# A change to a kernel

A Trainium2 kernel in raw Bass. Each change is traced through the code before it is run; then its result is given, and at the end why.

## The inputs

From the reference program:

~~~python
kernel_name = 'mk_decoder_postln_d2_seqx_r8_714a7e'
~~~

The reference program's inputs, by name, type and shape:

~~~text
x: float32 [8, 128, 256]
ctx_2048: float32 [8, 128, 256]
fside_S2_0: float32 [128]
L0_attn_w_qkv: float32 [256, 6144]
L0_attn_w_o: float32 [2048, 256]
L0_xattn_ssm_kernel: float32 [16, 256]
L0_xattn_D: float32 [16]
L0_ffn_gate: float32 [256, 32]
L0_ffn_gate_up_proj: float32 [32, 256, 192]
L0_ffn_down_proj: float32 [32, 96, 256]
L1_attn_wq: float32 [256, 256]
L1_attn_wk: float32 [64, 256]
L1_attn_wv: float32 [64, 256]
L1_attn_wo: float32 [256, 256]
L1_xattn_k: float32 [16, 256]
L1_ffn_Wg: float32 [704, 256]
L1_ffn_Wu: float32 [704, 256]
L1_ffn_Wd: float32 [256, 704]
L1_ffn_Wr: float32 [8, 256]
L1_ffn_Ag: float32 [8, 16, 256]
L1_ffn_Bg: float32 [8, 704, 16]
L1_ffn_Au: float32 [8, 16, 256]
L1_ffn_Bu: float32 [8, 704, 16]
L1_ffn_Ad: float32 [8, 16, 704]
L1_ffn_Bd: float32 [8, 256, 16]
~~~

## The kernel

This version passes the check below. Parts that the changes do not touch are left out, as marked.

~~~python
from contextlib import ExitStack
import concourse.bass as bass
from concourse import mybir
F32 = mybir.dt.float32
F32R = mybir.dt.float32r
BF16 = mybir.dt.bfloat16
U32 = mybir.dt.uint32
ALU = mybir.AluOpType
ACT = mybir.ActivationFunctionType
AX = mybir.AxisListType.X
P = 128
B, S, D = 8, 128, 256
DK = D // P
TOK = B * S
HALF = TOK // 2
EPS = 1e-5
NH, DH = 16, 128
CH, CI = 16, 8
NE0, TOP0, INTER = 32, 4, 96
NB0 = NE0 * INTER // P
NQ, NKV, HD = 32, 8, 8
REP = NQ // NKV
# ... lines 23 to 26 left out
ARENA = 16 * TOK
SHARED = ARENA - 4 * TOK - P
# ... lines 29 to 38 left out
R_GATE, R_WR, R_AG, R_AU = 0, NE0, NE0 + NE1, NE0 + NE1 + P
R_COLS = R_AU + P
Q_W, Q_WS, K_W, K_WS, V_W, O_W = 0, D, 2 * D, 3 * D, 4 * D, 4 * D + NKV * HD
Q_COLS = O_W + D
C_ID, C_COS, C_SIN, C_CAUSAL, C_HQ = 0, P, 2 * P, 3 * P, 4 * P
C_GROUP = C_HQ + REP
C_IOTA = C_GROUP + NKV // 2
CONST_COLS = C_IOTA + NE0
GATE, UP = (2, 0), (3, 1)
def count(value):
# ... lines 49 to 54 stand in the diff
    with eng.Fori(1, n // 2 - 1) as i:
        body(2 * i, 0)
        body(2 * i + 1, 1)
    body(n - 2, 0)
    body(n - 1, 1)
def decoder_layers(nc, x_nat, x_t, ctx_t, w_attn0, wo_attn0, toep0, skip0, w_res, w_moe, w_down0, sel3, w_attn1, toep1, bias1,
                   w_ffn1, w_low, sel_low, w_bd, consts, out):
    with ExitStack() as ctx:
        def sb(name, shape, dt=F32):
            return ctx.enter_context(nc.sbuf_tensor(name, shape, dt))
        def sem(name):
            return ctx.enter_context(nc.semaphore(name))
        bank = ctx.enter_context(nc.psum_tensor("bank", [P, 8, 512], F32))
        xN = sb("xN", [P, B, D])
        rN = sb("rN", [P, B, D])
        xT = sb("xT", [P, DK, TOK])
        xTh = sb("xTh", [P, DK, TOK], F32R)
        xTl = sb("xTl", [P, DK, TOK], F32R)
        cst = sb("cst", [P, CONST_COLS])
        wres = sb("wres", [P, DK, R_COLS])
# ... lines 75 to 88 left out
        ident = cst[:, C_ID:C_ID + P]
# ... lines 90 to 104 left out
        with ExitStack() as last_stage:
# ... lines 106 to 110 left out
            with ExitStack() as stacking:
                ahl = stacking.enter_context(nc.sbuf_tensor("ahl", [P, 2, 2, HALF], F32R))
                selp = stacking.enter_context(nc.sbuf_tensor("selp", [P, NE1, 2, P], F32R))
            HF = sb_last("HF", [P, 2, 6, 512])
            wd1 = sb_last("wd1", [P, FB, D])
# ... lines 116 to 122 stand in the diff
            VTch = sb_first("VTch", [P, TOK])
            VTcl = sb_first("VTcl", [P, TOK])
        arena = sb("arena", [P, ARENA])
        cT = sb("cT", [P, DK, B, S])
        wq1 = sb("wq1", [P, DK, Q_COLS])
        cut = [0]
        limit = [SHARED]
        def take(cols, fresh=False):
            if fresh:
                cut[0] = 0
            a = arena[:, cut[0]:cut[0] + cols]
            cut[0] += cols
            assert cut[0] <= limit[0]
            return a
# ... lines 137 to 141 left out
        outh = sb("outh", [P, 2, D], F32R)
        outl = sb("outl", [P, 2, D], F32R)
# ... lines 144 to 151 left out
        bx1v = take(2 * TOK).rearrange("p (l b s) -> p l b s", l=2, b=B)
        skr = take(2 * B * CH).rearrange("p (l n) -> p l n", l=2)
        toep = sb("toep", [P, 4, D])
        dskip = sb("dskip", [P, CH])
# ... lines 156 to 162 stand in the diff
        hit = take(B * NE0).rearrange("p (b e) -> p b e", b=B)
        rw = take(B * NE0).rearrange("p (b e) -> p b e", b=B)
        rwT = sb("rwT", [P, TOK], BF16)
# ... lines 166 to 173 stand in the diff
        limit[0] = ARENA - 4 * TOK
        TC = take(4 * TOK, True).rearrange("p (w r b t) -> p w r b t", w=2, r=2, b=B)
        TS = take(4 * TOK).rearrange("p (w r b t) -> p w r b t", w=2, r=2, b=B)
        ke = take(4 * 512).rearrange("p (s q t) -> p s q t", s=4, q=REP)
# ... lines 178 to 192 left out
        sel_in = sem("sel_in")
# ... lines 194 to 196 left out
        w_split = sem("w_split")
# ... lines 198 to 214 left out
        wo_split = sem("wo_split")
        hh_done = sem("hh_done")
        hl_done = sem("hl_done")
        out0_done = sem("out0_done")
        out0_banks = sem("out0_banks")
# ... lines 220 to 225 left out
        xt_high = sem("xt_high")
        xt_psum = sem("xt_psum")
        xt_act = sem("xt_act")
        xt_hl = sem("xt_hl")
# ... lines 230 to 236 left out
        bx1_done = sem("bx1_done")
        bx1v_done = sem("bx1v_done")
# ... lines 239 to 244 stand in the diff
        rwt_psum = sem("rwt_psum")
        rwt_done = sem("rwt_done")
        g_done = sem("g_done")
        u_done = sem("u_done")
        r_done = sem("r_done")
        silu_done = sem("silu_done")
        gu_done = sem("gu_done")
        h_done = sem("h_done")
        down_done = sem("down_done")
        qkv_psum = sem("qkv_psum")
        rope_done = sem("rope_done")
# ... lines 256 to 259 left out
        rot_done = sem("rot_done")
# ... lines 261 to 311 left out
        const_conv = sem("const_conv")
# ... lines 313 to 321 left out
        def _(sp):
# ... lines 323 to 400 left out
            for j, done in ((1, ln_x0), (0, ln_x1)):
                sp.wait_ge(done, 6 * B // 2)
                half = slice(j * B // 2, (j + 1) * B // 2)
# ... lines 404 to 406 left out
        def _(pool):
            def split_attn0(h, slot):
                pool.wait_ge(ring_in[slot], 8 * (h - slot) + 16)
                pool.wait_ge(proj_done, count(6 * (h - 1)))
# ... lines 411 to 416 left out
                pool.tensor_tensor(ringl[:, slot, :], ring[:, slot, 0:A_WO], ringh[:, slot, :].bitcast(F32),
                                   ALU.subtract).then_inc(w_split, 1)
# ... lines 419 to 423 left out
            def split_moe(n, slot):
                pool.wait_ge(ring_in[slot], 8 * (NH + n - slot) + 16)
                if isinstance(n, int) and n < 2:
                    pool.wait_ge(proj_done, 6 * NH)
                else:
                    pool.wait_ge(u_done, count(2 * (n - 1)))
                settle(pool, pool_settled)
                pool.tensor_copy(ringh[:, slot, 0:C_DOWN], ring[:, slot, 0:C_DOWN]).then_inc(hi_done, 1)
                pool.wait_ge(hi_done, NH + n)
                pool.tensor_tensor(ringl[:, slot, 0:C_DOWN], ring[:, slot, 0:C_DOWN],
                                   ringh[:, slot, 0:C_DOWN].bitcast(F32), ALU.subtract).then_inc(w_split, 1)
            def conv_products(layer, h, slot, left, right):
                pool.wait_ge(conv_done, count(2 * (CH * layer + h - 1)))
                for m in range(DK):
# ... lines 438 to 440 left out
                    pool.tensor_tensor(o, a, c, ALU.mult).then_inc(kv_done, 1)
# ... lines 442 to 450 left out
            pool.wait_ge(out0_banks, 4)
# ... lines 452 to 455 left out
            split_moe(0, 0)
            split_moe(1, 1)
            pool.wait_ge(wq1_in, 16)
# ... lines 459 to 472 stand in the diff
            ins.then_inc(ag_hi, 1)
            pool.wait_ge(ag_hi, 1)
            for k in range(DK):
                ins = pool.tensor_tensor(agl[:, k, :], wres[:, k, R_AG:R_AG + 2 * P], agh[:, k, :].bitcast(F32),
                                         ALU.subtract)
# ... lines 478 to 505 stand in the diff
            pool.wait_ge(bias1_in, 16)
            bb = bias_bc[:].unsqueeze(1).broadcast_to([P, B, S])
            for m in range(DK):
                ins = pool.tensor_tensor(bx1[:, m, :, :], cT[:, m, :, :], bb, ALU.mult)
            ins.then_inc(bx1_done, 1)
            pool.wait_ge(xt_act, 16)
# ... lines 512 to 529 left out
            def split_ffn1(f, slot):
                pool.wait_ge(ring_in[slot], 8 * (NH + NB0 + f - slot) + 16)
# ... lines 532 to 534 left out
                pool.wait_ge(hi_done, NH + NB0 + f)
                pool.tensor_tensor(ringl[:, slot, 0:F_BASE], ring[:, slot, 0:F_BASE],
                                   ringh[:, slot, 0:F_BASE].bitcast(F32), ALU.subtract).then_inc(w_split, 1)
# ... lines 538 to 566 left out
        def _(act):
            act.wait_ge(ring_in[0], 16)
            act.activation(ringh[:, 0, :], ring[:, 0, 0:A_WO], ACT.Copy).then_inc(hi_first, 1)
            def evac_q(h, slot, j):
                act.wait_ge(proj_done, 6 * h + 1 + j)
                act.wait_ge(s_done, count(2 * (h - 1)))
                act.activation(QT[:, slot, j * HALF:(j + 1) * HALF], bank[:, j, :], ACT.Copy)\
                    .then_inc(act_evac, 1)
            def evac_v(h, slot, j):
                act.wait_ge(proj_done, 6 * h + 5 + j)
                act.wait_ge(vc_done, count(2 * (h - 1)))
                act.activation(VT[:, slot, j * HALF:(j + 1) * HALF], bank[:, j, :], ACT.Copy)\
                    .then_inc(act_evac, 1)
            def exps(h, j):
                act.wait_ge(nmax_done, 2 * h + j + 1)
                act.wait_ge(el_done, count(2 * (h - 1) + j + 1))
# ... lines 583 to 586 left out
            def high_e(h, j):
                act.wait_ge(en_done, 2 * h + j + 1)
                act.wait_ge(csum_done, count(2 * (h - 1) + j + 1))
                half = slice(j * HALF, (j + 1) * HALF)
                act.activation(Eh[:, half], E[:, half], ACT.Copy).then_inc(eh_done, 1)
            def high_v(h, j):
                act.wait_ge(vc_done, 2 * h + j + 1)
                act.wait_ge(out0_done, h)
                half = slice(j * HALF, (j + 1) * HALF)
                act.activation(VTch[:, half], VTc[:, half], ACT.Copy).then_inc(vh_done, 1)
            def high_out(n, slot, used, at):
                act.wait_ge(outring_in[slot], 8 * (n - slot) + 16)
                act.wait_ge(used, at)
                act.activation(outh[:, slot, :], outring[:, slot, :], ACT.Copy).then_inc(wo_hi, 1)
# ... lines 601 to 616 left out
            for j in range(2):
                evac_q(0, 0, j)
# ... lines 619 to 630 stand in the diff
                    act.activation(xN[:, b, :], rN[:, b, :], ACT.Identity, bias=shift[:, i:i + 1],
                                   scale=rstd[:, b:b + 1]).then_inc(ln_x0, 1)
# ... lines 633 to 645 stand in the diff
                act.activation(diag[:, h % 4, :], ident, ACT.Identity, scale=dskip[:, h:h + 1]).then_inc(diag_done, 1)
            act.wait_ge(skip0_in, 16)
            act.wait_ge(const_in, 16)
            for h in range(4):
                skip_diagonal(h)
            norm_and_turn(0)
# ... lines 652 to 675 stand in the diff
                    act.wait_ge(weighed, t // 4 - 1)
                act.activation(PT[:, t % 8, :], bank[:, 6 + t % 2, :], ACT.Copy).then_inc(turned_out, 1)
            def evac_y(n):
# ... lines 679 to 681 left out
                act.activation(SF[:, n % 2, :], bank[:, 4, :], ACT.Copy).then_inc(y_evac, 1)
# ... lines 683 to 693 left out
            for n, (k, j) in enumerate(((0, 0), (1, 0), (0, 1), (1, 1))):
                act.wait_ge(y_psum, n + 1)
                act.activation(yT[:, k, 4 * j:4 * j + 4, :], bank[:, 2 * k + j, :].rearrange("p (b t) -> p b t", b=4),
                               ACT.Copy).then_inc(yt_evac, 1)
            norm_and_turn(3)
            norm_and_turn(4, high=True)
            def high_input(n):
                act.wait_ge(a_psum, n + 1)
                act.wait_ge(stack_psum, count(NE1 * (n - 1)))
                act.activation(ahl[:, n % 2, 0, :], bank[:, n, :], ACT.Copy).then_inc(a_hi, 1)
# ... lines 704 to 707 left out
            for n in range(4):
                for e in range(0, NE1, 2):
                    act.wait_ge(stack_psum, NE1 * n + e + 1)
                    act.activation(astk[:, n // 2, e, (n % 2) * HALF:(n % 2 + 1) * HALF], bank[:, 4 + (e + 1) % 4, :],
                                   ACT.Copy).then_inc(stack_act, 1)
                if n < 2:
                    high_input(n + 2)
            for k in range(2 * VAR * FB):
# ... lines 716 to 718 left out
                act.activation(SF[:, k % 2, :], bank[:, GATE[k % 2], :], ACT.Silu).then_inc(f_silu, 1)
            for c in range(2):
                act.wait_ge(wt_psum, c + 1)
                act.activation(SF[:, c, :], bank[:, c, :], ACT.Copy).then_inc(wt_evac, 1)
            norm_and_turn(5, turn=False, lead=1)
        @block.vector
        def _(dve):
            chained = [0]
            def link(ins):
                chained[0] += 1
                ins.then_inc(dve_chain, 1)
                dve.wait_ge(dve_chain, chained[0])
# ... lines 731 to 758 left out
            def low_e(h, j):
                dve.wait_ge(eh_done, 2 * h + j + 1)
                half = slice(j * HALF, (j + 1) * HALF)
                dve.tensor_tensor(El[:, half], E[:, half], Eh[:, half].bitcast(F32), ALU.subtract)\
                    .then_inc(el_done, 1)
            def low_v(h, j):
                dve.wait_ge(vh_done, 2 * h + j + 1)
                half = slice(j * HALF, (j + 1) * HALF)
                dve.tensor_tensor(VTcl[:, half], VTc[:, half], VTch[:, half].bitcast(F32), ALU.subtract)\
                    .then_inc(vl_done, 1)
            def low_out(n, slot):
                dve.wait_ge(wo_hi, n + 1)
                dve.tensor_tensor(outl[:, slot, :], outring[:, slot, :], outh[:, slot, :].bitcast(F32), ALU.subtract)\
                    .then_inc(wo_split, 1)
            def scale_v(h, slot, j):
                dve.wait_ge(csum_done, 2 * h + j + 1)
                dve.wait_ge(act_evac, 4 * h + 3 + j)
                dve.wait_ge(vl_done, count(2 * (h - 1) + j + 1))
                dve.tensor_tensor(VTc[:, j * HALF:(j + 1) * HALF], bank[:, 2 + j, :],
                                  VT[:, slot, j * HALF:(j + 1) * HALF], ALU.mult).then_inc(vc_done, 1)
# ... lines 779 to 793 left out
                scale_v(h, slot, 1)
                low_v(h, 1)
# ... lines 796 to 802 stand in the diff
                    dve.wait_ge(ln_x0, 4 * layer_norm)
                def add(q):
                    dve.wait_ge(produced, steps[q])
                    return dve.tensor_tensor(rN[:, 2 * q:2 * q + 2, :],
                                             bank[:, first_bank + q, :].rearrange("p (b d) -> p b d", b=2),
                                             xN[:, 2 * q:2 * q + 2, :], ALU.add)
# ... lines 809 to 814 stand in the diff
                    link(ins)
                    half = slice(4 * j, 4 * j + 4)
                    dve.tensor_scalar(ve[:, half], mv[:, half, 1], EPS, None, ALU.add).then_inc(ln_var, 1)
                    if j == lead:
                        link(dve.tensor_scalar(nmean[:], mv[:, half, 0], -1.0, None, ALU.mult))
                def deviation_inverse(j):
                    half = slice(4 * j, 4 * j + 4)
                    dve.wait_ge(ln_sd, 2 * layer_norm + (j != lead) + 1)
                    link(dve.reciprocal(rstd[:, half], sd[:, half]))
# ... lines 824 to 843 stand in the diff
                for l in range(DK):
                    s = 2 * (CH * layer + h) + l
                    dve.wait_ge(conv_done, s + 1)
                    dve.wait_ge(osum_done, count(s - 1))
                    g = gate[:, l, :, bass.ds(CI * h, CI)].unsqueeze(2).broadcast_to([P, B, CI, CI])
                    dve.tensor_tensor(prod[:, l, :].rearrange("p (b j i) -> p b j i", b=B, j=CI),
                                      bank[:, 2 * slot + l, :].rearrange("p (b j i) -> p b j i", b=B, j=CI),
                                      g, ALU.mult).then_inc(prod_done, 1)
# ... lines 852 to 857 left out
            xTv = xT[:].rearrange("p k (b s) -> p k b s", b=B)
            dve.wait_ge(xt_act, 4)
            def conv0(h, slot):
# ... lines 861 to 881 stand in the diff
                        link(dve.tensor_tensor(mask, mask, scratch, ALU.add))
            dve.wait_ge(logit_done, 1)
            lg = bank[:, 4, 0:B * NE0].rearrange("p (b e) -> p b e", b=B)
# ... lines 885 to 892 stand in the diff
            link(dve.tensor_tensor(rw, rw, r1[:].unsqueeze(2).broadcast_to([P, B, NE0]), ALU.mult))
            link(dve.tensor_copy(rw3[:, :, 0, :], rw))
            link(dve.tensor_tensor(rest, rw, rw3[:, :, 0, :], ALU.subtract))
            link(dve.tensor_copy(rw3[:, :, 1, :], rest))
# ... lines 897 to 933 stand in the diff
                .then_inc(yn_done, 1)
            def norm_y(n):
# ... lines 936 to 939 left out
                to = yN[:, n // 2, n % 2 * P:(n % 2 + 1) * P].rearrange("p (m q d) -> p q m d", q=REP, d=HD)
# ... lines 941 to 958 left out
            dve.wait_ge(xt_act, 16)
# ... lines 960 to 972 left out
            dve.wait_ge(osum_done, 4 * CH)
            for m in range(DK):
# ... lines 975 to 981 stand in the diff
            def stack_high(f, slot, q):
                if q == 0:
# ... lines 984 to 993 left out
            def low_input(n):
                dve.wait_ge(a_hi, n + 1)
                dve.tensor_tensor(ahl[:, n % 2, 1, :], bank[:, n, :], ahl[:, n % 2, 0, :].bitcast(F32),
                                  ALU.subtract).then_inc(a_lo, 1)
# ... lines 998 to 1026 left out
            def gated(f, e, c):
                k = 2 * (VAR * f + e) + c
                if e == 0:
                    if c == 0:
                        h = later[f]
                    else:
                        if f >= 2:
                            dve.wait_ge(f_wd, f - 1)
                        h = HB[:, f % 2, :]
                else:
                    n = NE1 * f + e - 1
                    if n >= 6:
                        dve.wait_ge(f_adp, 2 * ((n - 6) // EH) + c + 1)
                    h = HF[:, c, n % 6, :]
                dve.wait_ge(f_silu, k + 1)
                dve.wait_ge(up1_done, k + 1)
                dve.tensor_tensor(h, bank[:, UP[c], :], SF[:, c, :], ALU.mult).then_inc(f_mul, 1)
# ... lines 1044 to 1054 left out
        def _(pe):
            halves = [slice(0, HALF), slice(HALF, TOK)]
            def split_product(o, slot, col, j):
                for k in range(DK):
                    wc = slice(col + k * P, col + (k + 1) * P)
                    pe.matmul(o, ringh[:, slot, wc], xTh[:, k, halves[j]], start=(k == 0), stop=False)
                    pe.matmul(o, ringh[:, slot, wc], xTl[:, k, halves[j]], start=False, stop=False)
                    ins = pe.matmul(o, ringl[:, slot, wc], xTh[:, k, halves[j]], start=False, stop=(k == DK - 1))
                return ins
# ... lines 1064 to 1071 left out
            def scores(h, slot, j):
                pe.wait_ge(act_evac, 4 * h + 1 + j)
                pe.wait_ge(dve_evac, 2 * h + 1 + j)
                pe.wait_ge(vc_done, count(2 * h - 1 + j))
# ... lines 1076 to 1080 left out
            def key_weights(h, j):
                pe.wait_ge(el_done, 2 * h + j + 1)
                half = slice(j * HALF, (j + 1) * HALF)
                pe.matmul(bank[:, 2 + j, :], ones[:], Eh[:, half], start=True, stop=False)
                pe.matmul(bank[:, 2 + j, :], ones[:], El[:, half], start=False, stop=True).then_inc(csum_done, 1)
            def out_products(o, xh, xl, wh, wl, first, final):
                pe.matmul(o, xh, wh, start=first, stop=False, skip_group_check=True)
                pe.matmul(o, xl, wh, start=False, stop=False, skip_group_check=True)
                return pe.matmul(o, xh, wl, start=False, stop=final, skip_group_check=True)
            def attn_out(h, slot):
                pe.wait_ge(wo_split, h + 1)
                for b in range(B):
# ... lines 1093 to 1099 left out
                    if isinstance(h, int) and h == NH - 1 and b % 2 == 1:
                        ins.then_inc(out0_banks, 1)
# ... lines 1102 to 1119 left out
            pe.wait_ge(x_split, 1)
            for c in range(6):
                project(0, 0, c)
# ... lines 1123 to 1130 stand in the diff
                                           xN[:, b, k * P:(k + 1) * P], ident)
                        if b % 4 == 3:
                            ins.then_inc(xt_psum, 1)
            pe.wait_ge(const_in, 16)
            turn(0)
            def conv(layer, h, slot):
# ... lines 1137 to 1142 left out
                pe.wait_ge(prod_done, count(2 * n - 2))
# ... lines 1144 to 1164 left out
            pe.wait_ge(xt_act, 4)
            conv_layer(0)
            pe.wait_ge(osum_done, 2 * CH)
# ... lines 1168 to 1241 stand in the diff
                                    wq1[:, k, V_W:V_W + NKV * HD], start=(k == 0), stop=(k == DK - 1))
            ins.then_inc(v_psum, 1)
            pe.wait_ge(vn_ones, 1)
            pe.wait_ge(yn_done, 1)
            causal4 = causalb[:].unsqueeze(1).broadcast_to([P, REP, S])
            def scores1(n):
# ... lines 1248 to 1254 left out
                if n % 2 == 0:
                    pe.wait_ge(rot_done, 5 + 2 * r + b // 4)
# ... lines 1257 to 1309 left out
            pe.wait_ge(xt_act, 16)
            conv_layer(1)
            pe.wait_ge(sum_done, 1)
            turn_back()
            turn(4)
# ... lines 1315 to 1320 stand in the diff
                    pe.matmul(bank[:, n, :], agh[:, k, cols], xTl[:, k, halves[n % 2]], start=False, stop=False)
                    ins = pe.matmul(bank[:, n, :], agl[:, k, cols], xTh[:, k, halves[n % 2]],
# ... lines 1323 to 1330 left out
            for n in range(4):
                pe.wait_ge(a_lo, n + 1)
                for e in range(NE1):
# ... lines 1334 to 1336 left out
                    if e % 2 == 0:
                        pe.wait_ge(stack_act, count(m // 2 - 1))
                    else:
                        pe.wait_ge(stack_dve, count(m // 2 - 1))
# ... lines 1341 to 1345 left out
            pe.wait_ge(xt_hl, 12)
# ... lines 1347 to 1362 left out
            def down_ranks(f, slot, half):
                pe.wait_ge(adp_done, f + 1)
                for c in range(2):
                    pe.wait_ge(f_mul, 2 * (VAR * f + EH * (half + 1)) + c + 1)
# ... lines 1367 to 1485 left out
~~~

## The check

Each version is built for the chip and then run in the instruction-level simulator with its race detector on. The run must end, and the outputs must be finite and agree with the reference within bounds. A version can fail by a data race, a semaphore race, a deadlock, NaN or inf, wrong values, a read of memory that it has not written, or a refusal by the build. The simulator fills memory that was never written with NaN and refuses most reads of bytes that still belong to an earlier tile. The race detector takes semaphore waits and drains, with what follows from them, as order. Queue order serves between TensorE's matmuls and transposes, except in the row-tile case below; on another engine it does not order a compute instruction's write after an earlier compute instruction's read, whatever the distance. It also counts as data races, when nothing orders them, two engines on one PSUM bank and 32-partition quadrant, reads included; two matmuls from different row tiles of one tiling mode into one bank and quadrant; and two Pool instructions in which different Q7 cores both read or both write the same 16 partitions, the cores being counted from each operand's start partition. A wait on an engine's compute instruction covers its earlier compute instructions. Most reads of SBUF or PSUM bytes last written under another tensor's name are refused, padding included.

## Change 1, to the kernel above

~~~diff
--- before.py
+++ after.py
@@ -49,6 +49,8 @@
     return max(value, 0) if isinstance(value, int) else value
 def settle(eng, sem):
     eng.sem_inc(sem, 1)
+QKV_BANKS = (4, 5, 0, 2)
+EXPERT_ORDER = list(range(2 * NB0 - 4)) + [2 * NB0 - 4, 2 * NB0 - 2, 2 * NB0 - 3, 2 * NB0 - 1]
 def two_at_a_time(eng, n, body):
     body(0, 0)
     body(1, 1)
@@ -116,7 +118,9 @@
         with ExitStack() as first_stages:
             def sb_first(name, shape, dt=F32R):
                 return first_stages.enter_context(nc.sbuf_tensor(name, shape, dt))
-            sb_first("arena_start", [P, SHARED], F32)
+            sb_first("arena_start", [P, SHARED - 4 * HALF], F32)
+            HTh = sb_first("HTh", [P, 2, HALF])
+            HTl = sb_first("HTl", [P, 2, HALF])
             ones = sb_first("ones", [P, P])
             Eh = sb_first("Eh", [P, TOK])
             El = sb_first("El", [P, TOK])
@@ -156,7 +160,7 @@
         diag = sb("diag", [P, 4, P])
         bias_bc = sb("bias_bc", [P, S])
         SG = take(2 * 512, True).rearrange("p (s n) -> p s n", s=2)
-        H1 = take(2 * 512).rearrange("p (s n) -> p s n", s=2)
+        H1 = take(4 * 512).rearrange("p (s n) -> p s n", s=4)
         HT = take(2 * 512).rearrange("p (s n) -> p s n", s=2)
         e0 = take(B * NE0).rearrange("p (b e) -> p b e", b=B)
         rest = take(B * NE0).rearrange("p (b e) -> p b e", b=B)
@@ -166,8 +170,8 @@
         rw3 = sb("rw3", [P, B, 3, NE0], BF16)
         sel = sb("sel", [P, NB0 * P], BF16)
         selstage = take(NB0 * P)
-        HTh = Eh[:].rearrange("p (s n) -> p s n", s=2)
-        HTl = El[:].rearrange("p (s n) -> p s n", s=2)
+        logitT = take(2 * S)
+        assert cut[0] <= SHARED - 4 * HALF
         identb = sb("identb", [P, P], BF16)
         causalb = sb("causalb", [P, P], BF16)
         wqh, wql = (VTch, VTcl), (Eh, El)
@@ -239,6 +243,8 @@
         skr_done = sem("skr_done")
         skip_add = sem("skip_add")
         logit_done = sem("logit_done")
+        lt_psum = sem("lt_psum")
+        lt_evac = sem("lt_evac")
         logits_shifted = sem("logits_shifted")
         logits_exp = sem("logits_exp")
         rw3_done = sem("rw3_done")
@@ -459,14 +465,17 @@
             for k in range(DK):
                 ins = pool.tensor_copy(wqh[k][:], wq1[:, k, 0:4 * D])
             ins.then_inc(wq_hi, 1)
-            with pool.Fori(1, NB0 // 2) as i:
-                split_moe(2 * i, 0)
-                split_moe(2 * i + 1, 1)
-            pool.wait_ge(down_done, 2 * NB0)
             pool.wait_ge(wq_hi, 1)
             for k in range(DK):
                 pool.tensor_tensor(wql[k][:], wq1[:, k, 0:4 * D], wqh[k][:].bitcast(F32), ALU.subtract)\
                     .then_inc(wq_split, 1)
+            pool.wait_ge(sel_in, 16)
+            pool.tensor_copy(sel[0:3 * NE0, :], selstage[0:3 * NE0, :]).then_inc(const_conv, 1)
+            pool.tensor_copy(causalb[:], cst[:, C_CAUSAL:C_CAUSAL + P]).then_inc(const_conv, 1)
+            pool.tensor_copy(identb[:], ident).then_inc(const_conv, 1)
+            with pool.Fori(1, NB0 // 2) as i:
+                split_moe(2 * i, 0)
+                split_moe(2 * i + 1, 1)
             pool.wait_ge(wres_in, 16)
             for k in range(DK):
                 ins = pool.tensor_copy(agh[:, k, :], wres[:, k, R_AG:R_AG + 2 * P])
@@ -478,28 +487,29 @@
             ins.then_inc(wres_split, 1)
             hq = cst[:, C_HQ:C_HQ + REP].unsqueeze(2).broadcast_to([P, REP, S])
             def rotate(w, r, j):
-                n = 4 * w + 2 * r + j
+                n = 4 * j + 2 * w + r
                 pool.wait_ge(rope_done, 2 * n + 2)
                 b = slice(4 * j, 4 * j + 4)
                 pool.tensor_tensor(TC[:, w, r, b, :], TC[:, w, r, b, :], TS[:, w, r, b, :], ALU.add)\
                     .then_inc(rot_done, 1)
             def spread(b, r):
                 n = 2 * b + r
-                pool.wait_ge(rot_done, 5 + 2 * r + b // 4)
+                pool.wait_ge(rot_done, 4 * (b // 4) + 3 + r)
                 if n >= 4:
                     pool.wait_ge(scores1_done, 4 * (n - 3))
                 pool.tensor_tensor(ke[:, n % 4, :, :], TC[:, 1, r, b, :].unsqueeze(1).broadcast_to([P, REP, S]), hq,
                                    ALU.mult).then_inc(ke_done, 1)
+            rotate(0, 0, 0)
+            rotate(0, 1, 0)
             for r in range(2):
-                for j in range(2):
-                    rotate(0, r, j)
-            rotate(1, 0, 0)
-            spread(0, 0)
-            rotate(1, 0, 1)
-            rotate(1, 1, 0)
-            spread(0, 1)
-            rotate(1, 1, 1)
-            for b in range(1, B):
+                rotate(1, r, 0)
+                spread(0, r)
+            for r in range(2):
+                spread(1, r)
+            for w in range(2):
+                for r in range(2):
+                    rotate(w, r, 1)
+            for b in range(2, B):
                 for r in range(2):
                     spread(b, r)
             pool.wait_ge(wo_done, 4)
@@ -619,12 +629,14 @@
             for j in range(2):
                 evac_v(0, 0, j)
             two_at_a_time(act, NH, head)
-            def norm_and_turn(layer_norm, turn=True, high=False, lead=0):
+            def norm_and_turn(layer_norm, turn=True, high=False, lead=0, between=None):
                 def deviations(j):
                     half = slice(j * B // 2, (j + 1) * B // 2)
                     act.wait_ge(ln_var, 2 * layer_norm + (j != lead) + 1)
                     act.activation(sd[:, half], ve[:, half], ACT.Sqrt).then_inc(ln_sd, 1)
                 deviations(lead)
+                if between:
+                    between()
                 act.wait_ge(ln_scale, layer_norm + 1)
                 for i in range(B // 2):
                     b = lead * B // 2 + i
@@ -633,13 +645,15 @@
                 deviations(1 - lead)
                 if not turn:
                     return
-                for n, (k, j) in enumerate(((0, 0), (1, 0), (0, 1), (1, 1))):
-                    act.wait_ge(xt_psum, 4 * layer_norm + n + 1)
-                    act.activation(xT[:, k, j * HALF:(j + 1) * HALF], bank[:, 2 * k + j, :], ACT.Copy)\
-                        .then_inc(xt_act, 1)
-                    if high:
-                        act.activation(xTh[:, k, j * HALF:(j + 1) * HALF], bank[:, 2 * k + j, :], ACT.Copy)\
-                            .then_inc(xt_high, 1)
+                for j in range(2):
+                    for k in range(DK):
+                        act.wait_ge(xt_psum, 4 * layer_norm + 2 * j + k + 1)
+                        if high:
+                            act.activation(xTh[:, k, j * HALF:(j + 1) * HALF], bank[:, 2 * k + j, :], ACT.Copy)\
+                                .then_inc(xt_high, 1)
+                    for k in range(DK):
+                        act.activation(xT[:, k, j * HALF:(j + 1) * HALF], bank[:, 2 * k + j, :], ACT.Copy)\
+                            .then_inc(xt_act, 1)
             def skip_diagonal(h):
                 if h >= 4:
                     act.wait_ge(toep_fix, h - 3)
@@ -652,24 +666,46 @@
             for h in range(4, CH):
                 skip_diagonal(h)
             norm_and_turn(1, high=True)
+            def silu(i):
+                act.wait_ge(g_done, i + 1)
+                if i >= 2:
+                    act.wait_ge(gu_done, i - 1)
+                act.activation(SG[:, i % 2, :], bank[:, 3 * (i % 2), :], ACT.Silu).then_inc(silu_done, 1)
+            def high_half(i):
+                act.wait_ge(h_done, i + 1)
+                if i >= 2:
+                    act.wait_ge(down_done, i - 1)
+                act.activation(HTh[:, i % 2, :], HT[:, i % 2, :], ACT.Copy).then_inc(hh_done, 1)
+            def high_down(n):
+                if n < 2:
+                    high_out(NH + n, n % 2, out0_banks, 4)
+                else:
+                    high_out(NH + n, n % 2, down_done, 2 * (n - 1))
+            silu(0)
+            act.wait_ge(lt_psum, 1)
+            act.activation(logitT, bank[:, 6, 0:2 * S], ACT.Copy).then_inc(lt_evac, 1)
             act.wait_ge(logits_shifted, 1)
             act.activation(e0, e0, ACT.Exp).then_inc(logits_exp, 1)
-            def silus(n, slot):
-                for j in range(2):
-                    s = 2 * n + j
-                    act.wait_ge(g_done, s + 1)
-                    act.wait_ge(gu_done, count(s - 1))
-                    act.activation(SG[:, j, :], bank[:, 3 * j, :], ACT.Silu).then_inc(silu_done, 1)
-                    if j == 0:
-                        if isinstance(n, int) and n < 2:
-                            high_out(NH + n, slot, out0_banks, 4)
-                        else:
-                            high_out(NH + n, slot, down_done, 2 * (n - 1))
-                    act.wait_ge(h_done, s + 1)
-                    act.wait_ge(down_done, count(s - 1))
-                    act.activation(HTh[:, j, :], HT[:, j, :], ACT.Copy).then_inc(hh_done, 1)
-            two_at_a_time(act, NB0, silus)
-            norm_and_turn(2, high=True)
+            for i in range(1, 2 * NB0 - 4):
+                silu(i)
+                if i >= 3:
+                    high_half(i - 3)
+                if i % 2 == 0:
+                    high_down(i // 2 - 1)
+            silu(44)
+            high_half(41)
+            high_down(21)
+            high_half(42)
+            silu(45)
+            high_half(43)
+            high_half(44)
+            high_down(22)
+            silu(46)
+            high_half(45)
+            high_down(23)
+            high_half(46)
+            silu(47)
+            norm_and_turn(2, high=True, between=lambda: high_half(47))
             def evac_pt(t):
                 act.wait_ge(turned, t + 1)
                 if t >= 8:
@@ -796,7 +832,10 @@
             evac_k(0, 0, 0)
             evac_k(0, 0, 1)
             two_at_a_time(dve, NH, head)
-            def norm(layer_norm, produced, steps, first_bank=4, lead=0):
+            def norm(layer_norm, produced, steps, first_bank=4, lead=0, between=(None,) * 4):
+                def other(n):
+                    if between[n]:
+                        between[n]()
                 if layer_norm == 0:
                     dve.wait_ge(x_in, 16)
                 if layer_norm > 0:
@@ -809,6 +848,8 @@
                 def statistics(j):
                     for b in range(4 * j, 4 * j + 4):
                         ins = dve.bn_stats(st[:, b, :], rN[:, b, :])
+                    if j == lead:
+                        other(0)
                     link(ins)
                     for b in range(4 * j, 4 * j + 4):
                         ins = dve.bn_aggr(mv[:, b, :], st[:, b, :])
@@ -824,20 +865,28 @@
                 add(2 * lead)
                 link(add(2 * lead + 1))
                 statistics(lead)
-                add(2 - 2 * lead)
-                link(add(3 - 2 * lead))
+                if between[1]:
+                    other(1)
+                else:
+                    add(2 - 2 * lead)
+                    link(add(3 - 2 * lead))
                 deviation_inverse(lead)
                 dve.tensor_tensor(shift[:], nmean[:], rstd[:, 4 * lead:4 * lead + 4], ALU.mult).then_inc(ln_scale, 1)
+                if between[1]:
+                    other(2)
+                    add(2 - 2 * lead)
+                    link(add(3 - 2 * lead))
                 statistics(1 - lead)
                 deviation_inverse(1 - lead)
                 for b in range(4 - 4 * lead, B - 4 * lead):
                     dve.tensor_scalar(xN[:, b, :], rN[:, b, :], mv[:, b, 0:1], rstd[:, b:b + 1],
                                       ALU.subtract, ALU.mult).then_inc(ln_x1, 1)
-            def split_x(n_split):
-                for n, (k, j) in enumerate(((0, 0), (1, 0), (0, 1), (1, 1))):
-                    dve.wait_ge(xt_high, 4 * n_split + n + 1)
+                other(3)
+            def split_x(n_split, j):
+                for k in range(DK):
+                    dve.wait_ge(xt_high, 4 * n_split + 2 * j + k + 1)
                     half = slice(j * HALF, (j + 1) * HALF)
-                    dve.tensor_tensor(xTl[:, k, half], xT[:, k, half], xTh[:, k, half].bitcast(F32), ALU.subtract)\
+                    dve.tensor_tensor(xTl[:, k, half], bank[:, 2 * k + j, :], xTh[:, k, half].bitcast(F32), ALU.subtract)\
                         .then_inc(xt_hl, 1)
             norm(0, out0_banks, [1, 2, 3, 4])
             def conv_reduce(layer, h, slot, gate):
@@ -861,21 +910,22 @@
                 conv_reduce(0, h, slot, xTv)
             two_at_a_time(dve, CH, conv0)
             norm(1, ot_psum, [1, 2, 3, 4])
-            split_x(0)
-            dve.wait_ge(sel_in, 16)
-            dve.tensor_copy(sel[0:3 * NE0, :], selstage[0:3 * NE0, :]).then_inc(const_conv, 1)
-            dve.tensor_copy(causalb[:], cst[:, C_CAUSAL:C_CAUSAL + P]).then_inc(const_conv, 1)
-            link(dve.tensor_copy(identb[:], ident))
-            def chosen(values, n, top, mask, scratch):
+            for j in range(2):
+                split_x(0, j)
+            def chosen(values, n, top, mask, scratch, between=None):
                 for b in range(B):
                     ins = dve.max(top8[:, b, :], values[:, b, :])
                 link(ins)
                 for b in range(B):
+                    if b == B // 2 and between:
+                        between(1)
                     ins = dve.max_index(idx8[:, b, :], top8[:, b, :], values[:, b, :])
                 link(ins)
                 link(dve.tensor_copy(idxf[:], idx8[:]))
                 iota = cst[:, C_IOTA:C_IOTA + n].unsqueeze(1).broadcast_to([P, B, n])
                 for r in range(top):
+                    if r == 2 and between:
+                        between(2)
                     at = idxf[:, :, r:r + 1].broadcast_to([P, B, n])
                     link(dve.tensor_tensor(scratch if r else mask, iota, at, ALU.is_equal))
                     if r:
@@ -885,8 +935,25 @@
             link(dve.tensor_reduce(m1[:], lg, AX, ALU.max))
             dve.tensor_tensor(e0, lg, m1[:].unsqueeze(2).broadcast_to([P, B, NE0]), ALU.subtract)\
                 .then_inc(logits_shifted, 1)
+            def gated(i):
+                dve.wait_ge(silu_done, i + 1)
+                dve.wait_ge(u_done, i + 1)
+                dve.tensor_tensor(H1[:, i % 4, :], bank[:, 1, :], SG[:, i % 2, :], ALU.mult).then_inc(gu_done, 1)
+            def routed(i):
+                dve.wait_ge(r_done, i + 1)
+                dve.wait_ge(gu_done, i + 1)
+                if i >= 2:
+                    dve.wait_ge(hl_done, i - 1)
+                dve.tensor_tensor(HT[:, i % 2, :], bank[:, 2, :], H1[:, i % 4, :], ALU.mult).then_inc(h_done, 1)
+            def low_half(i):
+                dve.wait_ge(hh_done, i + 1)
+                dve.tensor_tensor(HTl[:, i % 2, :], HT[:, i % 2, :], HTh[:, i % 2, :].bitcast(F32), ALU.subtract)\
+                    .then_inc(hl_done, 1)
+            def low_down(n):
+                low_out(NH + n, n % 2)
+            gated(0)
             dve.wait_ge(logits_exp, 1)
-            chosen(e0, NE0, TOP0, hit, rest)
+            chosen(e0, NE0, TOP0, hit, rest, gated)
             link(dve.tensor_tensor(rw, hit, e0, ALU.mult))
             link(dve.tensor_reduce(s1[:], rw, AX, ALU.add))
             link(dve.reciprocal(r1[:], s1[:]))
@@ -897,37 +964,46 @@
             dve.tensor_tensor(rw3[:, :, 2, :], rest, rw3[:, :, 1, :], ALU.subtract).then_inc(rw3_done, 1)
             dve.wait_ge(rwt_psum, 1)
             dve.tensor_copy(rwT[0:3 * NE0, :], bank[0:3 * NE0, 5, :].bitcast(BF16)).then_inc(rwt_done, 1)
-            def experts(n, slot):
-                for j in range(2):
-                    s = 2 * n + j
-                    dve.wait_ge(silu_done, s + 1)
-                    dve.wait_ge(u_done, s + 1)
-                    dve.tensor_tensor(H1[:, j, :], bank[:, 1, :], SG[:, j, :], ALU.mult).then_inc(gu_done, 1)
-                    dve.wait_ge(r_done, s + 1)
-                    dve.wait_ge(gu_done, s + 1)
-                    dve.wait_ge(hl_done, count(s - 1))
-                    dve.tensor_tensor(HT[:, j, :], bank[:, 2, :], H1[:, j, :], ALU.mult).then_inc(h_done, 1)
-                    if j == 0:
-                        low_out(NH + n, slot)
-                    dve.wait_ge(hh_done, s + 1)
-                    dve.tensor_tensor(HTl[:, j, :], HT[:, j, :], HTh[:, j, :].bitcast(F32), ALU.subtract)\
-                        .then_inc(hl_done, 1)
-            two_at_a_time(dve, NB0, experts)
-            norm(2, down_done, [2 * NB0 - 1] * 2 + [2 * NB0] * 2)
-            split_x(1)
+            for i in range(3, 2 * NB0 - 4):
+                gated(i)
+                routed(i - 3)
+                low_half(i - 3)
+                if i % 2 == 1:
+                    low_down((i - 3) // 2)
+            gated(44)
+            routed(41)
+            low_half(41)
+            routed(42)
+            low_half(42)
+            low_down(21)
+            gated(45)
+            routed(43)
+            low_half(43)
+            routed(44)
+            low_half(44)
+            low_down(22)
+            routed(45)
+            gated(46)
+            low_half(45)
+            low_down(23)
+            routed(46)
+            low_half(46)
+            norm(2, down_done, [2 * NB0 - 2] * 2 + [2 * NB0] * 2,
+                 between=(lambda: gated(47), lambda: routed(47), lambda: low_half(47), lambda: split_x(1, 0)))
             dve.wait_ge(wq1_in, 16)
             cos = cst[:, C_COS:C_COS + P].unsqueeze(1).broadcast_to([P, 4, S])
             sin = cst[:, C_SIN:C_SIN + P].unsqueeze(1).broadcast_to([P, 4, S])
-            n = 0
-            for w in range(2):
-                for r in range(2):
-                    for j in range(2):
-                        for dst, table in ((TC, cos), (TS, sin)):
+            for j in range(2):
+                for w in range(2):
+                    for r in range(2):
+                        if (j, w, r) == (0, 1, 0):
+                            split_x(1, 1)
+                        for t, (dst, table) in enumerate(((TC, cos), (TS, sin))):
+                            n = 8 * j + 4 * w + 2 * r + t
                             dve.wait_ge(qkv_psum, n + 1)
                             dve.tensor_tensor(dst[:, w, r, 4 * j:4 * j + 4, :],
-                                              bank[:, n % 4, :].rearrange("p (b t) -> p b t", b=4),
+                                              bank[:, QKV_BANKS[n % 4], :].rearrange("p (b t) -> p b t", b=4),
                                               table, ALU.mult).then_inc(rope_done, 1)
-                            n += 1
             dve.wait_ge(v_psum, 1)
             dve.wait_ge(vn_ones, 1)
             dve.tensor_copy(Vn4[:, :, :, 0:HD], bank[:, 6, :].rearrange("p (b g d) -> p b g d", b=B, g=NKV))\
@@ -975,7 +1051,8 @@
                 ins = dve.tensor_tensor(oT[:, m, :, :], oT[:, m, :, :], bx1[:, m, :, :], ALU.add)
             ins.then_inc(sum_done, 1)
             norm(4, ot_psum, [5, 6, 7, 8])
-            split_x(2)
+            for j in range(2):
+                split_x(2, j)
             dve.wait_ge(sel_low_in, 16)
             dve.tensor_copy(selp[:].rearrange("p e h c -> p (e h c)"), lowraw[:, 1, :]).then_inc(sel_low_done, 1)
             QL = LOW // 4
@@ -1123,8 +1200,8 @@
             pe.wait_ge(ones_done, 1)
             two_at_a_time(pe, NH, head)
             attn_out(NH - 1, 1)
-            def turn(layer_norm):
-                for b in range(B):
+            def turn(layer_norm, batches=range(B)):
+                for b in batches:
                     pe.wait_ge(ln_x1 if b >= 4 else ln_x0, 4 * layer_norm + b % 4 + 1)
                     for k in range(DK):
                         ins = pe.transpose(bank[:, 2 * k + b // 4, (b % 4) * S:(b % 4 + 1) * S],
@@ -1168,74 +1245,118 @@
             turn_back()
             turn(1)
             pe.wait_ge(wres_in, 16)
-            pe.wait_ge(xt_act, 8)
-            for b in range(B):
+            def logits():
+                pe.wait_ge(xt_act, 8)
                 for k in range(DK):
-                    ins = pe.matmul(bank[:, 4, b * NE0:(b + 1) * NE0], xT[:, k, b * S:(b + 1) * S],
-                                    wres[:, k, R_GATE:R_GATE + NE0], start=(k == 0), stop=(k == DK - 1))
-            ins.then_inc(logit_done, 1)
+                    for g in range(4):
+                        ins = pe.matmul(bank[32 * g:32 * (g + 1), 6, 0:2 * S], wres[:, k, R_GATE:R_GATE + NE0],
+                                        xT[:, k, 2 * g * S:2 * (g + 1) * S], start=(k == 0), stop=(k == DK - 1))
+                ins.then_inc(lt_psum, 1)
+            def turn_logits():
+                pe.wait_ge(lt_evac, 1)
+                to = bank[:, 4, 0:B * NE0].rearrange("p (g i e) -> p i g e", g=4, i=2)
+                for i in range(2):
+                    ins = pe.transpose(to[:, i, :, :], logitT[:, i * S:(i + 1) * S], ident)
+                ins.then_inc(logit_done, 1)
             def turn_router():
                 pe.wait_ge(rw3_done, 1)
+                pe.wait_ge(const_conv, 3)
                 rwt = bank[0:3 * NE0, 5, :].bitcast(BF16)
                 for b in range(B):
                     ins = pe.transpose(rwt[:, b * S:(b + 1) * S], rw3[:, b, :, :].rearrange("p c e -> p (c e)"),
                                        identb[:])
                 ins.then_inc(rwt_psum, 1)
                 pe.wait_ge(rwt_done, 1)
-            def down(n, slot, j):
-                s = 2 * n + j
-                if j == 0:
-                    pe.wait_ge(wo_split, NH + n + 1)
-                pe.wait_ge(hl_done, s + 1)
+            def gates(i):
+                n, j = EXPERT_ORDER[i] // 2, EXPERT_ORDER[i] % 2
+                pe.wait_ge(w_split, NH + n + 1)
+                if i < 2:
+                    pe.wait_ge(xt_hl, 2 + 2 * i)
+                else:
+                    pe.wait_ge(silu_done, i - 1)
+                split_product(bank[:, 3 * (i % 2), :], n % 2, 0, j).then_inc(g_done, 1)
+            def ups(i):
+                n, j = EXPERT_ORDER[i] // 2, EXPERT_ORDER[i] % 2
+                if i == 0:
+                    pe.wait_ge(xt_hl, 4)
+                else:
+                    pe.wait_ge(gu_done, i)
+                split_product(bank[:, 1, :], n % 2, DK * P, j).then_inc(u_done, 1)
+            def routes(i):
+                n, j = EXPERT_ORDER[i] // 2, EXPERT_ORDER[i] % 2
+                if i >= 1:
+                    pe.wait_ge(h_done, i)
+                pe.matmul(bank[:, 2, :], sel[0:3 * NE0, n * P:(n + 1) * P], rwT[0:3 * NE0, halves[j]],
+                          start=True, stop=True).then_inc(r_done, 1)
+            def downs(i):
+                n, j = EXPERT_ORDER[i] // 2, EXPERT_ORDER[i] % 2
+                pe.wait_ge(wo_split, NH + n + 1)
+                pe.wait_ge(hl_done, i + 1)
                 for b in range(4 * j, 4 * j + 4):
                     t = slice((b % 4) * S, (b % 4 + 1) * S)
-                    ins = out_products(bank[:, 4 + b // 2, (b % 2) * D:(b % 2 + 1) * D], HTh[:, j, t], HTl[:, j, t],
-                                       outh[:, slot, :], outl[:, slot, :],
-                                       isinstance(n, int) and n == 0 and b % 2 == 0,
-                                       isinstance(n, int) and n == NB0 - 1)
+                    ins = out_products(bank[:, 4 + b // 2, (b % 2) * D:(b % 2 + 1) * D], HTh[:, i % 2, t], HTl[:, i % 2, t],
+                                       outh[:, n % 2, :], outl[:, n % 2, :], n == 0 and b % 2 == 0, n == NB0 - 1)
                 ins.then_inc(down_done, 1)
-            def experts(n, slot):
-                pe.wait_ge(w_split, NH + n + 1)
-                for j in range(2):
-                    s = 2 * n + j
-                    start = isinstance(n, int) and n == 0
-                    if not (start and j == 1):
-                        pe.wait_ge(silu_done, count(s - 1))
-                        split_product(bank[:, 3 * j, :], slot, 0, j).then_inc(g_done, 1)
-                    pe.wait_ge(gu_done, s)
-                    split_product(bank[:, 1, :], slot, DK * P, j).then_inc(u_done, 1)
-                    if start and j == 0:
-                        split_product(bank[:, 3, :], slot, 0, 1).then_inc(g_done, 1)
-                        turn_router()
-                    pe.wait_ge(h_done, s)
-                    pe.matmul(bank[:, 2, :], sel[0:3 * NE0, bass.ds(n * P, P)], rwT[0:3 * NE0, halves[j]],
-                              start=True, stop=True).then_inc(r_done, 1)
-                    if j == 1:
-                        down(n, slot, 0)
-                    elif not isinstance(n, int) or n > 0:
-                        down(n - 1, 1 - slot, 1)
-            pe.wait_ge(xt_hl, 4)
-            two_at_a_time(pe, NB0, experts)
-            down(NB0 - 1, 1, 1)
-            turn(2)
+            gates(0)
+            logits()
+            ups(0)
+            turn_logits()
+            for i in range(1, 2 * NB0 - 4):
+                gates(i)
+                ups(i)
+                if i == 3:
+                    turn_router()
+                if i >= 3:
+                    routes(i - 3)
+                if i >= 4:
+                    downs(i - 4)
+            gates(44)
+            ups(44)
+            routes(41)
+            downs(40)
+            routes(42)
+            gates(45)
+            ups(45)
+            routes(43)
+            downs(41)
+            routes(44)
+            downs(42)
+            gates(46)
+            routes(45)
+            downs(43)
+            ups(46)
+            downs(44)
+            routes(46)
+            downs(45)
+            gates(47)
+            ups(47)
+            routes(47)
+            downs(46)
+            downs(47)
+            turn(2, range(B // 2))
             pe.wait_ge(wq1_in, 16)
-            pe.wait_ge(xt_act, 12)
-            n = 0
-            for w in range(2):
-                for r in range(2):
-                    for j in range(2):
-                        for col in ((Q_W, Q_WS), (K_W, K_WS))[w]:
-                            pe.wait_ge(rope_done, count(n - 3))
+            for j in range(2):
+                for w in range(2):
+                    for r in range(2):
+                        if (j, w, r) == (0, 1, 0):
+                            turn(2, range(B // 2, B))
+                        for t in range(2):
+                            n = 8 * j + 4 * w + 2 * r + t
+                            if n >= 4:
+                                pe.wait_ge(rope_done, n - 3)
                             pe.wait_ge(xt_hl, 6 + 2 * j)
+                            if n == 2:
+                                pe.wait_ge(xt_act, 10)
+                            col = ((Q_W, Q_WS), (K_W, K_WS))[w][t]
                             for k in range(DK):
                                 pe.wait_ge(wq_split, k + 1)
                                 c = slice(col + r * P, col + (r + 1) * P)
-                                o = bank[:, n % 4, :]
+                                o = bank[:, QKV_BANKS[n % 4], :]
                                 pe.matmul(o, wqh[k][:, c], xTh[:, k, halves[j]], start=(k == 0), stop=False)
                                 pe.matmul(o, wqh[k][:, c], xTl[:, k, halves[j]], start=False, stop=False)
                                 ins = pe.matmul(o, wql[k][:, c], xTh[:, k, halves[j]], start=False, stop=(k == DK - 1))
                             ins.then_inc(qkv_psum, 1)
-                            n += 1
+            pe.wait_ge(xt_act, 12)
             for b in range(B):
                 for k in range(DK):
                     ins = pe.matmul(bank[:, 6, b * NKV * HD:(b + 1) * NKV * HD], xT[:, k, b * S:(b + 1) * S],
@@ -1315,6 +1436,7 @@
             pe.wait_ge(wres_split, 1)
             for n in range(4):
                 pe.wait_ge(xt_hl, 10 + 2 * (n % 2))
+                pe.wait_ge(xt_act, 18 + 2 * (n % 2))
                 for k in range(DK):
                     cols = slice((n // 2) * P, (n // 2 + 1) * P)
                     pe.matmul(bank[:, n, :], agh[:, k, cols], xTh[:, k, halves[n % 2]], start=(k == 0), stop=False)
~~~

### Trace

1. Hunks in order.
- Constants: `QKV_BANKS = (4, 5, 0, 2)`, and `EXPERT_ORDER` = 0..43, 44, 46, 45, 47.
- First-stage SBUF: `arena_start` shrinks by 4*HALF. `HTh` and `HTl` become own tensors of 2*HALF columns each.
- Arena: `H1` gets four slots, `logitT` is added with an assert, and the aliases on `Eh`/`El` go.
- Semaphores `lt_psum` and `lt_evac` are added.
- Pool: `wql` moves before the remaining splits. The `sel`, `causalb` and `identb` copies move here from DVE, and the rotate/spread order changes.
- ACT: `norm_and_turn` gains `between`, and its evacuation runs both xTh copies of a half before both xT copies. The expert loop is unrolled and pipelined.
- DVE: `norm` gains `between`. `split_x` takes j and reads `bank` instead of `xT`. Router, experts and rope are reordered.
- PE: partial `turn`, logits through bank 6 and a transpose, unrolled experts, new QKV banks, and a new `xt_act` wait before the `agh`/`agl` adapter products.

2. Space. SHARED = 16384 - 4096 - 128 = 12160, and SHARED - 4*HALF = 10112. The printed takes are SG 1024, H1 2048, HT 1024, four of 256, selstage 3072 and logitT 256, which is 8448, under 10112. The first-stage total is unchanged, since 4*HALF left `arena_start` and went into `HTh` and `HTl`. The `assert` closes the arena side.

3. Pool. Does `wql` (Eh, El) overwrite live data? `pool.wait_ge(out0_banks, 4)` stands earlier, and those increments sit on PE's `attn_out` of head 15, issued after its last `key_weights`. HTh no longer lives there, so dropping the `down_done` wait is sound. `const_conv` gets three increments, all printed ones from Pool, and PE waits for 3 before `turn_router`. Whether Pool has seen `const_in` before reading `cst` rests on left-out lines, as does the DMA of `selstage`.

4. Expert order. Positions 44..47 hold blocks 44, 46, 45, 47. Banks 4 and 5 (j=0) get their last product at position 45, so `down_done` 46 is right for `[2 * NB0 - 2] * 2`. `split_moe(23)` waits for u_done 44, which covers blocks 42 and 43 of the same slot. `high_down(23)` waits for down_done 44, which covers the downs of n=21. Both hold.

5. Expert pipeline, first trips. `silu(0)` needs g_done 1, and `gates(0)` precedes `logits` on PE. ACT then waits for lt_psum and evacuates bank 6; PE transposes into bank 4; DVE reduces. `gated(0)`, `gated(1)` and `gated(2)` run before and within `chosen`, with ACT's silu(1) and silu(2) after the exp. PE's `ups(1)` needs gu_done 1, and `gates(3)` needs silu_done 2. `turn_router` at i=3 needs rw3_done, but before it `ups(3)` needs gu_done 3, which `between(2)` supplies. No cycle appears.

6. Tail. `gates(47)` needs silu_done 46 and `ups(47)` needs gu_done 47. DVE gives `gated(46)` before `norm(2)`, and `gated(47)` inside it after bn_stats. That norm's first add needs down_done 46, and PE's `downs(45)` comes before `gates(47)`. ACT's `silu(47)` precedes its wait on `ln_var`. DVE's `routed(47)` follows in `other(1)` and `high_half(47)` in ACT's `between`. This order resolves too.

7. New evacuation against `split_x`. ACT for layer norm 1, j=0, now does: xTh from bank 0 (xt_high 1), xTh from bank 2 (xt_high 2), then `act.activation(xT[:, k, ...], bank[:, 2 * k + j, :], ACT.Copy)` from bank 0 (xt_act 5) and from bank 2 (xt_act 6). DVE now does `dve.wait_ge(xt_high, 4 * n_split + 2 * j + k + 1)` and then `dve.tensor_tensor(xTl..., bank[:, 2 * k + j, :], xTh...)`. With n_split=0, j=0, k=0 it waits for xt_high 1 and reads bank 0.

Does anything order DVE's read of bank 0 against ACT's second read of bank 0? On DVE the wait is met by ACT's first xTh copy, before the xT copy is issued. DVE has no wait on `xt_act` between norm(1) and this read. On ACT, between the xTh copies and the xT copies, there is only the `xt_psum` wait for k=1, an increment by PE's transposes, and no wait on `xt_hl`. Neither engine waits for the other.

The Trainium skill's PSUM page says ScalarE and VectorE reading one bank and quadrant at once raises PSUM_COLLISION, reads against reads included. Both reads cover all 128 partitions of bank 0. The old `split_x` read `xT` from SBUF, so this pair is new.

8. The same pair for the other banks. For j=0, k=1, DVE waits for xt_high 2 and reads bank 2 while ACT's xT copy of bank 2 comes after xt_high 2, again unordered. Banks 1 and 3 repeat it for j=1. Layer norms 2 and 4 use the same helper, so the pair returns there.

9. Is `gates(0)` ordered behind ACT? It writes bank 0 after `pe.wait_ge(xt_hl, 2 + 2 * i)`, here 2, and `w_split` 17. xt_hl 2 implies xt_high 2 only, not xt_act 5. The `pe.wait_ge(xt_act, 8)` stands in `logits()`, issued after `gates(0)`. So PE's write of bank 0 is also unordered with ACT's xT copy out of bank 0, which could even spoil xT. By contrast QKV has `if n == 2: pe.wait_ge(xt_act, 10)`, and the adapter products have `xt_act, 18 + ...`.

10. Remaining places. Logits put four column tiles at partitions 32g of bank 6 with K=128, so there is one row tile and disjoint quadrants. The transpose's output order g, i, e matches the b = 2g+i layout of `lg`. Bank 4 is freed by DVE before `downs(0)`, which needs hl_done 1. The rope index n = 8j+4w+2r+t agrees with Pool: rotate waits for rope_done 2n+2 with n = 4j+2w+r, and spread waits for rot_done 4(b//4)+3+r, the w=1 result. These close.

11. Weighing. The ACT and DVE reads of banks 0 to 3 after layer norm 1 have no wait between them on any schedule, and PE's `gates(0)` write of bank 0 lacks one as well. No deadlock or space fault was found ahead of them. The forecast is a data race, met first as a PSUM bank conflict between ACT's xT copy and DVE's `split_x`.

Verdict before the run: it fails with a data race (chance of passing: 4 in 100).

### Result

The version failed with a data race.

~~~text
PsumBankConflict: PSUM bank conflict (core 0): DVE READ(bank) and the earlier Activation READ(bank) both use PSUM bank 0, partitions 0-31, and nothing orders them: the earlier instruction is Activation instruction #308 and engine DVE is only synchronized with Activation instructions through #306.
Prior Instruction I-1153 : ACT Activation out=[dt.float32@xT_set:[[2048, 128], [1, 512]]] in=[dt.float32@bank_set:[[4096, 128], [1, 512]], 0, 1, 0] func=ActivationFunctionType.Copy  update:S[xt_act]++1
Current Instruction I-2848 : DVE TensorTensor wait:S[xt_high]>=1 out=[dt.float32r@xTl_set:[[2048, 128], [1, 512]]] in=[dt.float32@bank_set:[[4096, 128], [1, 512]], dt.float32@xTh_set:[[2048, 128], [1, 512]]] op=AluOpType.subtract  update:S[xt_hl]++1
~~~

## Trying a fix

Step 7 found it: Activation #308 is the `xT` copy from bank 0, while `xt_high` 1 synchronizes DVE only through #306. A `xt_act` wait inside `split_x` orders step 8's pairs too and, through `xt_hl`, step 9's `gates(0)` write, which an ACT-side wait would leave open.

~~~diff
--- before.py
+++ after.py
@@ -886,4 +886,5 @@
                 for k in range(DK):
                     dve.wait_ge(xt_high, 4 * n_split + 2 * j + k + 1)
+                    dve.wait_ge(xt_act, 4 * (1, 2, 4)[n_split] + 2 * j + k + 1)
                     half = slice(j * HALF, (j + 1) * HALF)
                     dve.tensor_tensor(xTl[:, k, half], bank[:, 2 * k + j, :], xTh[:, k, half].bitcast(F32), ALU.subtract)\
~~~

The splits follow layer norms 1, 2 and 4, so the counts run 5 to 8, 9 to 12 and 17 to 20. ACT gives each half's `xt_act` before it waits for the next half's transposes, so `split_x(1, 0)` cannot close a cycle with PE's second `turn`. Each bank then has ACT, DVE and PE in order. The remaining risk is a second fault in the reordered pipeline or in left-out lines that reuse the arena. Chance of passing: 83 in 100.

The patched version passed the check.

The run confirms that the added `xt_act` wait ends the reported bank conflict and brings no deadlock; the patched version was not run on a chip. It cures the fault. Each subtraction now starts only after the `xT` copy of its own bank. The one for k=0 may still run beside the `xT` copy for k=1, which reads another bank. The `xt_high` wait becomes redundant. That `gates(0)` is ordered through `xt_hl` 2 follows from the code; a direct `xt_act` 6 wait there would state it, untried.

## Why change 1 failed

The rule is that accesses of two engines to one PSUM bank and 32-partition quadrant must be ordered by a wait or a drain, or by what follows from them, reads against reads included. It comes from the check and from the Trainium skill's PSUM page.

Before the change, each `xT` copy stood ahead of its `xTh` copy, so `xt_high` came after both ACT reads of the bank, and `split_x` read `xT` from SBUF. The change gave up both protections.

A chip can be harmed: that page reports an error and wrong data for overlapping ScalarE and VectorE reads. Whether these two overlap in time was not run.

The trace in hindsight. Step 7 decided it, but one phrase in it is false: "between the xTh copies and the xT copies, there is only the `xt_psum` wait for k=1". That wait stands before the second `xTh` copy, and nothing stands between that copy and the first `xT` copy. The finding is unaffected.

Step 9's second fault is real by the code, though no message names it. The patched version lacks it, since there `xt_hl` 2 follows `xt_act` 6.

Step 3 rested on left-out lines for `const_in`, the `selstage` DMA and where the last `key_weights` stands.

To carry over. When a change reorders PSUM evacuations or moves a reader from the SBUF copy to the bank, check that every other engine's access to the same bank and quadrant is ordered either before or after the reader's, reads included.
